# A change to a kernel

A Trainium2 kernel in raw Bass. Each change is traced through the code before it is run; then its result is given, and at the end why.

## The inputs

From the reference program:

~~~python
kernel_name = 'mk_gnn_ffn_d4_gnn_r8_9f68f3'
~~~

The reference program's inputs, by name, type and shape:

~~~text
x: float32 [2500, 256]
src: int32 [80000]
dst: int32 [80000]
L0_gnn_W_l: float32 [256, 256]
L0_gnn_W_r: float32 [256, 256]
L0_gnn_b_r: float32 [256]
L0_ffn_Wr: float32 [256, 8]
L0_ffn_br: float32 [8]
L0_ffn_W1: float32 [8, 256, 512]
L0_ffn_b1: float32 [8, 512]
L0_ffn_W2: float32 [8, 512, 256]
L0_ffn_b2: float32 [8, 256]
L0_ffn_gamma: float32 [256]
L0_ffn_beta: float32 [256]
L1_gnn_W: float32 [256, 256]
L1_gnn_b: float32 [256]
L1_gnn_gamma: float32 [256]
L1_gnn_beta: float32 [256]
L1_ffn_router_w1: float32 [256, 128]
L1_ffn_router_b1: float32 [128]
L1_ffn_router_w2: float32 [128, 6]
L1_ffn_router_b2: float32 [6]
L1_ffn_expert_w1: float32 [6, 256, 256]
L1_ffn_expert_b1: float32 [6, 256]
L1_ffn_expert_w2: float32 [6, 256, 256]
L1_ffn_expert_b2: float32 [6, 256]
L1_ffn_expert_w3: float32 [6, 256, 256]
L1_ffn_expert_b3: float32 [6, 256]
L2_gnn_W1: float32 [256, 1024]
L2_gnn_b1: float32 [1024]
L2_gnn_W2: float32 [1024, 256]
L2_gnn_b2: float32 [256]
L2_ffn_gamma: float32 [256]
L2_ffn_beta: float32 [256]
L2_ffn_Wr: float32 [256, 8]
L2_ffn_br: float32 [8]
L2_ffn_W1: float32 [8, 256, 512]
L2_ffn_b1: float32 [8, 512]
L2_ffn_W2: float32 [8, 512, 256]
L2_ffn_b2: float32 [8, 256]
L3_gnn_W: float32 [256, 64]
L3_gnn_Wl: float32 [4, 64]
L3_gnn_Wr: float32 [4, 64]
L3_gnn_b: float32 [64]
L3_ffn_Wr: float32 [256, 8]
L3_ffn_br: float32 [8]
L3_ffn_W1: float32 [8, 256, 256]
L3_ffn_b1: float32 [8, 256]
L3_ffn_g1: float32 [8, 256]
L3_ffn_be1: float32 [8, 256]
L3_ffn_m1: float32 [8, 256]
L3_ffn_v1: float32 [8, 256]
L3_ffn_W2: float32 [8, 256, 256]
L3_ffn_b2: float32 [8, 256]
L3_ffn_g2: float32 [8, 256]
L3_ffn_be2: float32 [8, 256]
L3_ffn_m2: float32 [8, 256]
L3_ffn_v2: float32 [8, 256]
L3_ffn_Wo: float32 [8, 256, 256]
L3_ffn_bo: float32 [8, 256]
~~~

## The kernel

This version passes the check below. Parts that the changes do not touch are left out, as marked.

~~~python
from contextlib import ExitStack
import concourse.bass as bass
from concourse import mybir
F32 = mybir.dt.float32
F32R = mybir.dt.float32r
F16 = mybir.dt.float16
I32 = mybir.dt.int32
ALU = mybir.AluOpType
ACT = mybir.ActivationFunctionType
AX = mybir.AxisListType
P = 128
N = 2500
D = 256
DK = D // P
NT = -(-N // P)
NP = NT * P
BLK = 512
NB = NP // BLK
TB = BLK // P
# ... lines 20 to 37 stand in the diff
Y_SCALE = 2048.0
AGG_SCALE = 2.0 / Y_SCALE
EPS = 1e-5
EXP_TOP = 88.7
BIG = 3.0e38
ds = bass.ds
HEADS, DO = 4, 64
DA = DO + 1
PW = 4 * DA
class Steps:
    def __init__(self, eng, sem, base=0):
        self.eng, self.sem, self.n = eng, sem, base
    def step(self, ins):
        ins.then_inc(self.sem, 1)
        self.n = self.n + 1
    def join(self, ins):
        self.step(ins)
        self.eng.wait_ge(self.sem, self.n)
# ... lines 56 to 60 left out
    return ap.rearrange("(k p) -> p k", p=P)
def phase_setup(nc, m, x, src, dst):
    sem = nc.alloc_semaphore
    main_in, tail_in, edges_in = sem("main_in"), sem("tail_in"), sem("edges_in")
    tail_zeroed, made, dve_own = sem("tail_zeroed"), sem("consts_made"), sem("setup_dve")
    turned, turned_rng, turned_row = sem("edges_turned"), sem("range_turned"), sem("range_row")
    full = N // P
# ... lines 68 to 74 stand in the diff
        nc.sbuf_tensor("bounds", [P, 2, GC, NH], F32) as bounds,
        nc.sbuf_tensor("strip_low", [P, 2, 2], F32) as strip_low,
        nc.sbuf_tensor("column_no", [P, 2, GC, NG], F32) as column_no,
        nc.sbuf_tensor("bounds_row", [P, 2, GC, NG], F32) as bounds_row,
        nc.sbuf_tensor("touch", [P, 3, GC, NG], F32) as touch,
# ... lines 80 to 86 stand in the diff
        @block.sync
        def _(sp):
            sp.dma_start(edge_i[0:NG, 0, :], src.rearrange("(p e) -> p e", p=NG)).then_inc(edges_in, 16)
            sp.dma_start(edge_i[0:NG, 1, :], dst.rearrange("(p e) -> p e", p=NG)).then_inc(edges_in, 16)
            sp.dma_start(m.x[:, 0:full, :], x[0:full * P, :].rearrange("(t p) d -> p t d", p=P)).then_inc(main_in, 16)
            sp.wait_ge(tail_zeroed, 1)
            sp.dma_start(m.x[0:N - full * P, full, :], x[full * P:N, :]).then_inc(tail_in, 16)
            sp.wait_ge(main_in, 16)
            sp.wait_ge(tail_in, 16)
        @block.gpsimd
        def _(pool):
            own = Steps(pool, made)
            pool.memset(m.x[:, full, :], 0.0).then_inc(tail_zeroed, 1)
            own.step(pool.memset(m.ones[:, :], 1.0))
            own.join(pool.memset(m.ident[:, :], 0.0))
            own.join(pool.affine_select(out=m.ident[:, :], in_=m.ident[:, :], compare_op=ALU.not_equal, fill=1.0,
                                        base=0, pattern=[[-1, P]], channel_multiplier=1))
            pool.tensor_scalar(m.half16[:, :], m.ident[:, :], 0.5, None, ALU.mult)
            pool.tensor_scalar(m.one16[:, :], m.ident[:, :], 1.0, None, ALU.mult)
# ... lines 106 to 120 stand in the diff
            own.step(pool.iota(m.part_no[:, :], pattern=[[0, 1]], base=0, channel_multiplier=1,
                               allow_small_or_imprecise_dtypes=True))
        @block.vector
# ... lines 124 to 155 stand in the diff
                own.join(dve.tensor_copy(bounds_row[0:NH, i, :, :],
                                         ps[0:NH, 4 + 2 * i:6 + 2 * i, :, :].rearrange("p b q n -> p (b q) n")[:, 0:GC, 0:NG]))
            low, high = (bounds_row[0:NH, i, :, :].rearrange("p k g -> p (k g)") for i in range(2))
            t0, t1, t2 = (touch[0:NH, i, :, :].rearrange("p k g -> p (k g)") for i in range(3))
            less, more = (column_no[0:NH, i, :, :].rearrange("p k g -> p (k g)") for i in range(2))
            for u in range(2):
                first, last = ends[0:NH, u, 0:1], ends[0:NH, u, 1:2]
                own.join(dve.tensor_scalar(t0, high, strip_low[0:NH, u, 0:1], None, ALU.is_ge))
                own.join(dve.scalar_tensor_tensor(t0, low, strip_low[0:NH, u, 1:2], t0, ALU.is_lt, ALU.mult))
                own.step(dve.tensor_tensor(t1, t0, less, ALU.mult))
                own.join(dve.tensor_tensor(t2, t0, more, ALU.mult))
                own.step(dve.tensor_reduce(first, t1, AX.X, ALU.min))
                own.join(dve.tensor_reduce(last, t2, AX.X, ALU.max))
                own.join(dve.tensor_scalar(first, first, float(NCOL), float(NCOL - 1), ALU.add, ALU.min))
                own.join(dve.tensor_scalar(last, first, 1.0, last, ALU.add, ALU.max))
            dve.sem_inc(turned_rng, 1)
            dve.wait_ge(turned_row, 4)
            span = ends_row[0:1, 0, :]
            own.join(dve.tensor_copy(ends_row[0:1, :, :].rearrange("a i (u t) -> a i u t", u=2),
                                     ps[0:1, 3, :, 0:NH].rearrange("a (i u) t -> a i u t", i=2)))
            own.join(dve.tensor_copy(m.ranges[0:1, :, :].rearrange("a t (i q) -> a i t q", i=2),
                                     ends_row[0:1, :, :].rearrange("a i (t q) -> a i t q", q=QS)))
# ... lines 178 to 205 stand in the diff
                    pe.transpose(ps[0:1, 3, 2 * i + u, 0:NH], ends[0:NH, u, i:i + 1],
                                 m.ident[0:NH, 0:NH]).then_inc(turned_row, 1)
# ... lines 208 to 222 stand in the diff
        nc.sbuf_tensor("row_low", [P, 2, NP], F16) as row_low,
        nc.psum_tensor("count_ps", [P, 4, BLK], F32) as acc,
# ... lines 225 to 285 stand in the diff
                          high[:, u, :, q * WD:(q + 1) * WD], start=False, stop=True,
                          skip_group_check=True).then_inc(rest_mm, 1)
            def turn(t, u, b):
                pe.wait_ge(low_out, t * QS + (QS + 4))
                pe.wait_ge(row_out, t * NB4 + (b + 1))
                for part, v in enumerate((high, low)):
# ... lines 292 to 294 left out
                mm.then_inc(turned, 1)
            def tile(t, u, i, before):
                for q in range(QS):
                    sums(t, q, i)
                    if q:
                        rest(t, u, q - 1)
# ... lines 301 to 312 stand in the diff
            with pe.Fori(1, NT // GT) as g:
                group(g, False)
            rest(NT - 1, 1, QS - 1)
            for b in range(NB4):
                turn(NT - 1, 1, b)
        @block.scalar
        def _(act):
            act.sem_inc(low_out, 4)
            act.sem_inc(row_out, 2)
            def copy_high(t, u, q):
                act.wait_ge(rest_mm, t * QS + (q + 1))
                act.activation(high[:, u, :, q * WD:(q + 1) * WD], acc[:, q % 4, 0:KW].rearrange("p (s d) -> p s d", d=WD),
                               ACT.Copy, scale=0.5).then_inc(high_out, 1)
            def copy_low(t, u, q):
                act.wait_ge(rest_mm, t * QS + (q + 2))
                act.activation(low[:, u, :, q * WD:(q + 1) * WD], acc[:, q % 4, 0:KW].rearrange("p (s d) -> p s d", d=WD),
                               ACT.Copy, scale=0.5).then_inc(low_out, 1)
            def copy_row(t, u, b, stored):
                if b == 0 and stored is not None:
                    act.wait_ge(row_stored[u], stored)
                act.wait_ge(turned, t * NB4 + (b + 1))
                cut = slice(b * BLK, (b + 1) * BLK)
                act.activation(row_high[:, u, cut], tps[:, (u + b) % 2, 0, :], ACT.Copy, accum_out=m.deg_part[:, ds(t, 1), b])
                act.activation(row_low[:, u, cut], tps[:, (u + b) % 2, 1, :], ACT.Copy,
                               accum_out=m.deg_part[:, ds(t, 1), NB4 + b]).then_inc(row_out, 1)
            def tile(t, u, before, stored, row):
                if stored is not None:
                    act.wait_ge(high_stored[u], stored)
                    act.wait_ge(low_stored[u], stored)
                    act.wait_ge(turned, t * NB4 - NB4)
                for q in range(QS):
# ... lines 344 to 346 left out
                    elif before:
                        copy_low(t - 1, 1 - u, QS - 1)
# ... lines 349 to 353 left out
            with act.Fori(0, NT // 2 - 2) as i:
# ... lines 355 to 357 left out
            copy_low(NT - 1, 1, QS - 1)
# ... lines 359 to 361 left out
        def _(sp):
            def flat(v):
                return v.rearrange("p s n -> p (s n)")
            tile = sp.alloc_register("tile_stored")
            need_low, need_row = sp.alloc_register("low_parts"), sp.alloc_register("row_parts")
            sp.reg_mov(tile, 0)
            sp.reg_mov(need_low, QS + 4)
            sp.reg_mov(need_row, NB4 + 2)
            with sp.Fori(0, NT // 2):
                for u in range(2):
                    t = sp.snap(tile)
                    sp.wait_ge(low_out, sp.snap(need_low))
                    sp.dma_start(m.AT_high[ds(t, 1), :, :].rearrange("a p n -> (a p) n"), flat(high[:, u, :, :])
# ... lines 375 to 377 left out
                    sp.wait_ge(row_out, sp.snap(need_row))
# ... lines 379 to 397 left out
def phase_norm(nc, m, name, src, out, outT=None, gamma=None, beta=None, scale=None, finish=None, kept=None):
    sem = nc.alloc_semaphore
    dve_own, want_root, root, ready = (sem(f"{name}_{s}") for s in ("dve", "want_root", "root", "ready"))
    turned, turned_out, affine_in = (sem(f"{name}_{s}") for s in ("turned", "turned_out", "affine_in"))
# ... lines 402 to 414 left out
    with (
        nc.sbuf_tensor(f"{name}_st", [P, NT, 6], F32) as st,
        nc.sbuf_tensor(f"{name}_mean", [P, NT], F32) as mean,
        nc.sbuf_tensor(f"{name}_var", [P, NT], F32) as var,
        nc.sbuf_tensor(f"{name}_tmp", [P, NT], F32) as tmp,
        nc.sbuf_tensor(f"{name}_gb", [P, 2, D], F32) as gb,
        nc.psum_tensor(f"{name}_ps", [P, 4, TB, P], F32) as ps,
        nc.Block() as block,
    ):
# ... lines 424 to 440 left out
        def _(dve):
            own = Steps(dve, dve_own)
            for t in range(NT):
                dve.bn_stats(st[:, t, :], src[:, t, :]).then_inc(dve_own, 1)
            own.n = NT
            dve.wait_ge(dve_own, NT)
# ... lines 447 to 450 left out
            for t in range(NT):
                dve.tensor_scalar(out[:, t, :], src[:, t, :], mean[:, t:t + 1], tmp[:, t:t + 1],
                                  ALU.subtract, ALU.mult).then_inc(ready if gamma is None else plain, 1)
# ... lines 454 to 459 left out
        def _(pool):
            own = Steps(pool, pool_own)
            if gamma is not None:
                pool.wait_ge(affine_in, 32)
                for b in range(PC):
                    pool.wait_ge(plain, (b + 1) * TB)
                    affine(own, pool, b).then_inc(pool_ready, 1)
            if scale is not None:
                for b in range(NB):
                    v = out[:, b * TB:(b + 1) * TB, :]
                    pool.wait_ge(turned, (b + 1) * DK)
                    pool.tensor_tensor(v, v, scale[:, b * TB:(b + 1) * TB].unsqueeze(2).to_broadcast([P, TB, D]), ALU.mult)
        @block.scalar
        def _(act):
            act.wait_ge(want_root, 1)
            act.activation(var[:, :], var[:, :], ACT.Sqrt).then_inc(root, 1)
            if outT is not None:
                for b in range(NB):
                    for k in range(DK):
                        n = b * DK + k
                        act.wait_ge(turned, n + 1)
                        act.activation(outT[:, k, b * BLK:(b + 1) * BLK],
                                       ps[:, n % 4, :, :].rearrange("p q n -> p (q n)"), ACT.Copy).then_inc(turned_out, 1)
        @block.tensor
        def _(pe):
            if outT is not None:
                for b in range(NB):
# ... lines 487 to 492 left out
                    for k in range(DK):
# ... lines 494 to 498 left out
                        mm.then_inc(turned, 1)
def phase_degrees(nc, m):
    sem = nc.alloc_semaphore
    dve_own, root, spread, diag, copied, topped, top_turned = (
        sem(f"deg_{s}") for s in ("dve", "root", "spread", "diag", "copied", "topped", "top_turned"))
    with (
        nc.sbuf_tensor("deg_t", [P, 4, NT], F32) as t4,
        nc.sbuf_tensor("deg_diag", [P, 2, TB, P], F32) as dg,
        nc.sbuf_tensor("deg_top", [P, 2], F32) as top,
        nc.psum_tensor("deg_ps", [P, 2, BLK], F32) as ps,
        nc.psum_tensor("deg_top_ps", [P, BLK], F32) as top_ps,
# ... lines 510 to 537 left out
        def _(act):
            act.wait_ge(dve_own, 6)
            act.activation(t4[:, 1:3, :], t4[:, 1:3, :], ACT.Sqrt).then_inc(root, 1)
            for b in range(NB):
                act.wait_ge(spread, b + 1)
                act.activation(m.dinv_row[:, b * BLK:(b + 1) * BLK], ps[:, b % 2, :], ACT.Copy).then_inc(copied, 1)
        @block.tensor
        def _(pe):
            pe.wait_ge(topped, 1)
            pe.transpose(top_ps[0:1, 0:P], top[:, 0:1], m.ident[:, :]).then_inc(top_turned, 1)
            for b in range(NB):
                pe.wait_ge(diag, b + 1)
                if b >= 2:
                    pe.wait_ge(copied, b - 1)
                pe.matmul(ps[:, b % 2, :], m.ones[:, :], dg[:, b % 2, :, :].rearrange("p q n -> p (q n)"),
                          start=True, stop=True).then_inc(spread, 1)
def phase_transpose_weights(nc, m, mats):
    sem = nc.alloc_semaphore
    loaded, turned, copied = (sem(f"wturn_{s}") for s in ("loaded", "turned", "copied"))
# ... lines 557 to 561 left out
    with (
        nc.sbuf_tensor("wturn_in", [P, len(mats), DK, D], F32) as w_in,
        nc.sbuf_tensor("spare_before", [P, P], F32) as before,
        nc.sbuf_tensor("spare_no", [P, P], F32) as spare_no,
        nc.sbuf_tensor("spare_rows", [P, NT, 2], F32) as row_no,
        nc.sbuf_tensor("spare_flag", [P, NT], F32) as flag,
        nc.sbuf_tensor("spare_scan", [P, 2, FRONT + NT], F32) as scan,
        nc.sbuf_tensor("spare_pick", [P, NT, P], F32) as pick,
        nc.sbuf_tensor("spare_at", [P, 2], F32) as at,
        nc.sbuf_tensor("spare_at_i", [P, 1], I32) as at_i,
        nc.sbuf_tensor("spare_low", [P, 2, NP], F16) as low,
        nc.psum_tensor("wturn_ps", [P, 2, DK, D], F32) as ps,
        nc.psum_tensor("spare_ps", [P, BLK], F32) as sps,
        nc.Block() as block,
    ):
        @block.sync
        def _(sp):
            for i, (w, _o) in enumerate(mats):
                sp.dma_start(w_in[:, i, :, :], rows(w)).then_inc(loaded, 16)
            sp.wait_ge(kept, 1)
            sp.dma_start(m.A_high[NT - 1, first:P, :], low[first:P, 1, :]).then_inc(stored, 16)
            sp.wait_ge(stored, 16)
        @block.gpsimd
        def _(pool):
            own = Steps(pool, consts)
            own.join(pool.memset(before[:, :], 1.0))
            own.step(pool.affine_select(out=before[:, :], in_=before[:, :], compare_op=ALU.is_gt, fill=0.0,
                                        base=0, pattern=[[1, P]], channel_multiplier=-1))
            own.step(pool.iota(spare_no[:, :], pattern=[[1, P]], base=0, channel_multiplier=0,
                               allow_small_or_imprecise_dtypes=True))
            own.step(pool.iota(row_no[:, :, 0], pattern=[[P, NT]], base=0, channel_multiplier=1,
                               allow_small_or_imprecise_dtypes=True))
# ... lines 594 to 619 left out
        def _(dve):
# ... lines 621 to 626 left out
            for i, by in enumerate((1, 2, 4, 8, 16)):
                old, new = scan[:, i % 2, :], scan[:, (i + 1) % 2, :]
# ... lines 629 to 646 left out
def phase_gather(nc, m, name, y, kind, w=None, w_self=None, bias=None):
    sem = nc.alloc_semaphore
# ... lines 649 to 653 left out
    with (
        nc.sbuf_tensor(f"{name}_at", [P, 2, TB, NT, P], F16) as at,
# ... lines 656 to 739 left out
        def _(act):
            for c in range(NB):
                act.activation(y2[:, 0, c * TB:(c + 1) * TB, :], y[:, c * TB:(c + 1) * TB, :], ACT.Copy,
                               scale=Y_SCALE).then_inc(y_high, 1)
            if kind == "keep":
                return
            for b in range(NB):
                act.wait_ge(lin_mm, b)
                if kind == "mean":
                    act.activation(own_x[:, :, :], m.xT[:, :, b * BLK:(b + 1) * BLK], ACT.Copy).then_inc(selfed, 1)
                act.wait_ge(agg_mm, b + 1)
                act.activation(agg[:, :, :], ps[:, :, :], ACT.Copy, scale=AGG_SCALE).then_inc(agg_out, 1)
# ... lines 752 to 780 left out
def softmax_steps(own, dve, exp, lg, top, tmp, T, EX):
    def wide(a):
# ... lines 783 to 789 left out
def top2_picks(own, dve, lg, s, no, T, EX):
    def wide(a):
# ... lines 792 to 807 left out
def top2_steps(own, dve, exp, lg, s, no, wd, T, EX):
    def wide(a):
# ... lines 810 to 815 left out
def weight_views(m, widths):
    flat, at, views = m.xn[:, :, :].rearrange("p t d -> p (t d)"), 0, []
# ... lines 818 to 822 left out
def phase_route(nc, m, name, kind, EX, wr, br, bout, dest, base, wr1=None, br1=None, ahead=None):
    sem = nc.alloc_semaphore
    T = 1 if kind == "mean" else NT
    loaded, dve_own, act_own, want_exp, exped, pe_own, pe_hid, act_hid, w_ready, mixed, added, w_turned = (
# ... lines 827 to 832 left out
        sb = lambda n, shape, dt=F32: ctx.enter_context(nc.sbuf_tensor(f"{name}_{n}", shape, dt))
# ... lines 834 to 850 left out
        block = ctx.enter_context(nc.Block())
# ... lines 852 to 854 left out
        def _(sp):
            sp.dma_start(wr_sb[:, :, :], rows(wr)).then_inc(loaded, 16)
            sp.dma_start(br_sb[:, :], br.partition_broadcast(P)).then_inc(loaded, 16)
            sp.dma_start(bo_sb[0:EX, :], bout).then_inc(loaded, 16)
            if kind == "mlp":
                sp.dma_start(w1_sb[:, :, :], rows(wr1)).then_inc(loaded, 16)
                sp.dma_start(b1_sb[:, :], per_partition(br1), allow_slow_non_contiguous=True).then_inc(loaded, 16)
            if ahead is not None:
                widths, mats = ahead
                for view, w in zip(weight_views(m, widths), mats):
                    sp.dma_start(view[:, 0, :, :], w(0)).then_inc(ahead_in, 16)
                sp.wait_ge(ahead_in, 16 * len(mats))
# ... lines 867 to 973 left out
def phase_routed(nc, m, name, kind, EX, wr, br, widths, mats, biases, bout, func, RB, held, wr1=None, br1=None):
    sem = nc.alloc_semaphore
    r = Mem()
    r.EX, r.RB, r.held, r.func, r.mats = EX, RB, held, func, mats
    r.NH = NH = len(widths)
# ... lines 979 to 989 left out
    loaded, dve_own, want_exp, exped, logits, pe_hid, act_hid, consts = (
# ... lines 991 to 1004 left out
    with ExitStack() as ctx:
        sb = lambda n, shape, dt=F32: ctx.enter_context(nc.sbuf_tensor(f"{name}_{n}", shape, dt))
# ... lines 1007 to 1011 left out
        with ExitStack() as wctx:
# ... lines 1013 to 1016 left out
            with ExitStack() as rctx:
# ... lines 1018 to 1037 left out
                lo_no, hi_no, tile_no = rb("lo_no", [P, P], F16), rb("hi_no", [P, NPT], F16), rb("tile_no", [P, 2 * NT], F16)
                many, ends_e = rb("many", [P, EX, MOSTB]), rb("ends_e", [P, EX, EX])
                blocks, end_b, base = (rb(n, [P, EX]) for n in ("blocks", "end_b", "base"))
                met, met_e = rb("met", [1, NBK, EX]), rb("met_e", [1, NBK])
                at = rb("at", [P, 2, NT])
# ... lines 1043 to 1047 left out
                put, get, off = (rb(n, [P, NPT]) for n in ("put", "get", "off"))
# ... lines 1049 to 1054 left out
                with nc.Block() as block:
# ... lines 1056 to 1077 left out
                    def _(pool):
# ... lines 1079 to 1081 left out
                        own.join(pool.affine_select(out=tri_f[:, :], in_=tri_f[:, :], compare_op=ALU.is_gt, fill=0.0,
                                                    base=0, pattern=[[1, P]], channel_multiplier=-1))
# ... lines 1084 to 1087 left out
                        own.step(pool.affine_select(out=upto[:, :, :], in_=upto[:, :, :], compare_op=ALU.is_ge, fill=0.0,
                                                    base=0, pattern=[[1, EX], [-1, EX]], channel_multiplier=0))
# ... lines 1090 to 1094 left out
                        own.step(pool.iota(trash[:, :], pattern=[[P, NPT]], base=PAIRS + P, channel_multiplier=1,
                                           allow_small_or_imprecise_dtypes=True))
# ... lines 1097 to 1234 left out
def routed_blocks(nc, m, name, r):
    sem = nc.alloc_semaphore
    EX, RT, RB, NBK, NH, FT, KT = r.EX, r.RT, r.RB, r.NBK, r.NH, r.FT, r.KT
# ... lines 1238 to 1243 left out
    turned, x_high, x_low, y_mm, y_out = (sem(f"{name}_{s}") for s in ("turned", "x_high", "x_low", "y_mm", "y_out"))
# ... lines 1245 to 1261 left out
        sb = lambda n, shape, dt=F32: ctx.enter_context(nc.sbuf_tensor(f"{name}_{n}", shape, dt))
# ... lines 1263 to 1271 left out
            def _(sp):
                def weights(i, b):
                    if b + 2 < NBK:
                        sp.wait_ge(w_low[i], b + 1)
                        r.load_weights(sp, b + 2, i)
                stages(weights, nothing, nothing, nothing)
# ... lines 1278 to 1399 left out
    sem = nc.alloc_semaphore
# ... lines 1401 to 1405 left out
        def _(sp):
            for b in range(NB):
                whole = min(TB, N // P - b * TB)
                for u in range(2):
                    row = u * NP + b * BLK
                    sp.dma_start(pairs[:, u, b * TB:b * TB + whole, :],
                                 pair_y[row:row + whole * P, :].rearrange("(t p) d -> p t d", p=P)).then_inc(got[b], 16)
                    if whole < TB:
                        row += whole * P
                        sp.dma_start(pairs[0:first, u, NT - 1, :], pair_y[row:row + first, :]).then_inc(got[b], 16)
        @block.vector
        def _(dve):
            own = Steps(dve, own_sem)
            for b in range(NB):
                dve.wait_ge(got[b], 64 if b == NB - 1 else 32)
                for u in range(2):
                    for t in range(b * TB, (b + 1) * TB):
                        R = first if t == NT - 1 else P
                        ins = dve.scalar_tensor_tensor(m.x[0:R, t, :], pairs[0:R, u, t, :], pair_w[0:R, u, t:t + 1],
                                                       m.x[0:R, t, :], ALU.mult, ALU.add)
                        own.step(ins)
                    if u == 0:
                        dve.wait_ge(own_sem, own.n)
def phase_experts(nc, m, name, EX, func, widths, mats, biases, dest, weight=None, picked=False, bn=None,
                  loaded=False):
    sem = nc.alloc_semaphore
    NH = len(widths)
# ... lines 1433 to 1447 left out
    with ExitStack() as ctx:
        sb = lambda n, shape, dt=F32: ctx.enter_context(nc.sbuf_tensor(f"{name}_{n}", shape, dt))
# ... lines 1450 to 1469 left out
        block = ctx.enter_context(nc.Block())
        per_pair = 2 * NB
        pairs = EX // 2
        def load_pair(eng, e2):
            for u in range(2):
                e = e2 * 2 + u
                if picked:
# ... lines 1477 to 1479 left out
                    for k in range(FT[0]):
                        at = bass.IndirectOffsetOnAxis(ap=m.w2_rows[:, u, k:k + 1], axis=0)
# ... lines 1482 to 1497 left out
        def low_weights(eng, e2, u, lo, hi=NL):
# ... lines 1499 to 1519 left out
        def _(pool):
            if picked:
                load_pair(pool, 0)
            low_weights(pool, 0, 0, first_low)
            low_weights(pool, 0, 1, 0)
            if pairs > 1:
                with pool.Fori(1, pairs) as e2:
                    for u in range(2):
                        low_weights(pool, e2, u, 0)
# ... lines 1529 to 1714 left out
    sem = nc.alloc_semaphore
# ... lines 1716 to 1718 left out
        def _(sp):
            sp.dma_start(r[:, :], row.partition_broadcast(P)).then_inc(row_in, 16)
        @block.vector
        def _(dve):
            dve.wait_ge(row_in, 16)
            dve.tensor_tensor(m.x[:, :, :], m.x[:, :, :], r[:, :].unsqueeze(1).to_broadcast([P, NT, D]), ALU.add)
def phase_attention(nc, m, W, Wl, Wr, b):
# ... lines 1726 to 1732 left out
    sem = nc.alloc_semaphore
# ... lines 1734 to 1739 left out
    masked, used, plain_a, used_plain, evicted, acc_read, fin_done, exp_done, tail = (
# ... lines 1741 to 1744 left out
    with ExitStack() as ctx:
        def sb(n, shape, dt=F32):
            return ctx.enter_context(nc.sbuf_tensor(f"att_{n}", shape, dt))
# ... lines 1748 to 1754 left out
        acc = sb("acc", [P, max(2 * TB * (GRP + 1) * PW, NT * (2 * DA + H + DA + max(P, 2 * DA)))])
        plain = sb("plain", [P, ARING, BLK], F32R)
        S = sb("masked", [P, RING, BLK], F32R)
        o, fin, neg = sb("o", [P, TB, GRP, DA]), sb("fin", [P, TB, GRP, DO]), sb("neg", [P, TB, GRP, DO])
        rs = sb("rs", [P, 2, TB, GRP])
        ps = ctx.enter_context(nc.psum_tensor("att_ps", [P, 8, BLK], F32))
# ... lines 1761 to 1768 left out
        at = NT * (2 * DA + H + DA)
# ... lines 1770 to 1782 left out
        with nc.Block() as block:
            @block.sync
            def _(sp):
                sp.dma_start(w_sb[:, :, :], rows(W)).then_inc(w_in, 16)
                for i, w in enumerate((Wl, Wr)):
                    sp.dma_start(wlr[:, i, :], w.rearrange("h d -> d h"), allow_slow_non_contiguous=True).then_inc(w_in, 16)
                sp.dma_start(bias[:, :], b.partition_broadcast(P)).then_inc(w_in, 16)
                sp.wait_ge(xl_mm, NB)
                for i in range(4):
                    counts(sp, 0, i)
                sp.wait_ge(el_out, NB)
                sp.dma_start(m.el_row[:, :], el_row).then_inc(el_kept, 16)
                sp.wait_ge(el_kept, 16)
                for it in range(2):
                    lines(sp, it)
            @block.gpsimd
            def _(pool):
                own = Steps(pool, consts)
                own.step(pool.iota(spare_no[:, :], pattern=[[1, P]], base=0, channel_multiplier=0,
                                   allow_small_or_imprecise_dtypes=True))
                pool.tensor_scalar(m.x[:, :, :], m.x[:, :, :], 1.0, None, ALU.subtract)
                for i in range(1, 2 * H, 2):
                    pool.wait_ge(high_done, i + 1)
                    h, k = i // 2, i % 2
                    xh = X[h // GRP][:, :, h % GRP, :]
                    pool.tensor_tensor(xh[:, :, (2 * k + 1) * DA:(2 * k + 2) * DA], part[i % PARTS],
                                       xh[:, :, 2 * k * DA:(2 * k + 1) * DA], ALU.subtract).then_inc(low_done, 1)
# ... lines 1810 to 1843 left out
            def _(act):
# ... lines 1845 to 1853 left out
                for i in range(2 * H):
                    act.wait_ge(weighted, i + 1)
                    h, k = i // 2, i % 2
                    act.activation(X[h // GRP][:, :, h % GRP, 2 * k * DA:(2 * k + 1) * DA], part[i % PARTS],
                                   ACT.Copy).then_inc(high_done, 1)
            @block.vector
            def _(dve):
                own = Steps(dve, own_sem)
                def wide(v):
                    return v.unsqueeze(1).to_broadcast([P, NT, H])
                dve.wait_ge(consts, 1)
                dve.tensor_tensor(pick, spare_no[:, :].unsqueeze(1).to_broadcast([P, NT, P]),
                                  m.spare_col[:, :].unsqueeze(2).to_broadcast([P, NT, P]), ALU.is_equal).then_inc(picked, 1)
# ... lines 1867 to 1876 left out
                dve.sem_inc(placed, 1)
# ... lines 1878 to 1893 left out
                dve.sem_inc(ask, 4)
# ... lines 1895 to 1915 left out
        with nc.Block() as block:
            @block.sync
            def _(sp):
                for it in range(1, IT):
                    for i in range(4):
                        seen = (i + 1) * QN
                        sp.wait_ge(masked, (it - 1) * GRP * NT + (GRP - 1) * NT + seen)
                        sp.wait_ge(plain_a, (it - 1) * NT + seen)
                        counts(sp, it, i)
                    if it + 1 < IT:
                        sp.wait_ge(masked, it * GRP * NT)
                        lines(sp, it + 1)
            @block.vector
            def _(dve):
                own = Steps(dve, tail)
                def mask(it, u, t):
# ... lines 1932 to 1937 left out
                    if n >= RING:
                        dve.wait_ge(used, n - RING + 1)
                    dve.scalar_tensor_tensor(S[:, n % RING, :], EL[:, it % 2, u - 1, :], thr[:, t, h:h + 1], A[:, t, :],
                                             ALU.is_gt, ALU.mult).then_inc(masked, 1)
                def finish(it):
# ... lines 1943 to 1960 left out
                    dve.sem_inc(acc_read, 1)
# ... lines 1962 to 1995 left out
            def _(act):
                def evict(it, u):
# ... lines 1998 to 2002 left out
                    else:
                        act.wait_ge(used, it * GRP * NT + u * NT)
                    act.activation(sums[:, it % 2, :, u, :], ps[:, n % 2 * TB:(n % 2 + 1) * TB, 0:PW], ACT.Copy).then_inc(evicted, 1)
# ... lines 2006 to 2008 left out
                for it in range(IT):
                    for t in range(NT):
# ... lines 2011 to 2014 left out
                        act.activation(plain[:, n % ARING, :], A[:, t, :], ACT.Copy).then_inc(plain_a, 1)
# ... lines 2016 to 2025 left out
            def _(pe):
                for it in range(IT):
                    g = it // NB
                    for u in range(GRP + 1):
# ... lines 2030 to 2032 left out
                        for t in range(NT):
# ... lines 2034 to 2038 left out
                            else:
                                k = it * GRP * NT + (u - 1) * NT + t
                                pe.wait_ge(masked, k + 1)
                                side, done = S[:, k % RING, :], used
# ... lines 2043 to 2052 left out
        def _(sp):
            sp.dma_start(out[0:full * P, :].rearrange("(t p) d -> p t d", p=P), m.x[:, 0:full, :]).then_inc(stored, 16)
            sp.dma_start(out[full * P:N, :], m.x[0:N - full * P, full, :]).then_inc(stored, 16)
            sp.wait_ge(stored, 32)
def program(nc, i, out, upto=99):
    m = Mem()
    m.A_high, m.A_low = (nc.dram_tensor(f"counts_{n}", (NT, P, NP), F16, kind="Internal").ap() for n in ("high", "low"))
    m.el_row = nc.dram_tensor("att_el_row", (4, NP), F32, kind="Internal").ap()
    m.AT_high, m.AT_low = (nc.dram_tensor(f"counts_t_{n}", (NT, P, NP), F16, kind="Internal").ap() for n in ("high", "low"))
    with ExitStack() as ctx:
        def sb(name, shape, dt=F32):
            return ctx.enter_context(nc.sbuf_tensor(name, shape, dt))
        m.x = sb("x_tok", [P, NT, D])
        m.xT = sb("x_feat", [P, DK, NP])
        m.ident, m.ones = sb("ident", [P, P]), sb("ones", [P, P])
        m.zeros16, m.half16 = sb("zeros16", [P, P], F16), sb("half16", [P, P], F16)
# ... lines 2069 to 2081 stand in the diff
        m.w1_rows, m.w2_rows = sb("w1_rows", [P, 2, DK], I32), sb("w2_rows", [P, 2, FH // P], I32)
        def token_tiles(name):
            tiles = ctx.enter_context(ExitStack())
            m.xn, m.o = (tiles.enter_context(nc.sbuf_tensor(f"{name}_tok", [P, NT, D], F32)) for name in (f"{name}xn", f"{name}o"))
            return tiles
        turned = ctx.enter_context(ExitStack())
# ... lines 2088 to 2095 stand in the diff
            turned.close()
            live.append(token_tiles("later_"))
        def without_tiles(name, phase, *args):
            live.pop().close()
            phase(nc, m, *args)
            live.append(token_tiles(name))
        def expert_mats(*ws):
            return [lambda e, w=w: w[ds(e, 1), :, :].rearrange("a (k p) n -> p (a k) n", p=P) for w in ws]
        def expert_bias(*bs):
            return [lambda e, b=b: b[ds(e, 1), :].rearrange("a (k p) -> p (a k)", p=P) for b in bs]
# ... lines 2106 to 2155 left out
def kernel(**inputs):
# ... lines 2157 to 2162 left out
    for name, value in inputs.items():
        a = _np.ascontiguousarray(value)
        arrays[f"in_{name}"] = a
        views[name] = nc.dram_tensor(f"in_{name}", a.shape, _mybir.dt.from_np(a.dtype), kind="ExternalInput").ap()
# ... lines 2167 to 2170 left out
~~~

## The check

Each version is built for the chip and then run in the instruction-level simulator with its race detector on. The run must end, and the outputs must be finite and agree with the reference within bounds. A version can fail by a data race, a semaphore race, a deadlock, NaN or inf, wrong values, a read of memory that it has not written, or a refusal by the build. The simulator fills memory that was never written with NaN and refuses most reads of bytes that still belong to an earlier tile.

## Change 1, to the kernel above

~~~diff
--- before.py
+++ after.py
@@ -20,18 +20,19 @@
 E = 80000
 GC = 5
 NG = E // (GC * P)
-HALF = NP // 2
 NCOL = E // P
 UN = 4
 SR = 8
-GT = 2
+GT = 4
+LOT = 32
+LOW = -2048
+NUMBERS = 4096
 NCOLP = NCOL + UN
 WD = 16
 QS = P // WD
 NS = NP // WD
 KW = WD * NT
 TURNS = (2, 3, 4, 5, 6)
-MOST = NS * (-(-NCOL // UN))
 FAR = 6.0e4
 FH = 512
 EXACT16 = 2048.0
@@ -68,7 +69,7 @@
     NH = NS // 2
     with (
         nc.sbuf_tensor("edge_i", [P, 2, GC * P], I32) as edge_i,
-        nc.sbuf_tensor("edge_b", [P, 2, GC * P], I32) as edge_b,
+        nc.sbuf_tensor("edge_b", [P, 5, GC * P], I32) as edge_b,
         nc.sbuf_tensor("edge_f", [P, 2, GC * P], F32) as edge_f,
         nc.sbuf_tensor("edge_t", [P, 2, GC * P], F32) as edge_t,
         nc.sbuf_tensor("key_ends", [P, 2, GC], F32) as key_ends,
@@ -80,7 +81,6 @@
         nc.sbuf_tensor("ends", [P, 2, 2], F32) as ends,
         nc.sbuf_tensor("ends_row", [1, 2, NS], F32) as ends_row,
         nc.sbuf_tensor("span_i", [1, NS], I32) as span_i,
-        nc.sbuf_tensor("sum_row", [1, 2, 2 * NS], F32) as sum_row,
         nc.psum_tensor("turn_ps", [P, 8, 4, P], F32) as ps,
         nc.Block() as block,
     ):
@@ -106,15 +106,12 @@
             pool.tensor_scalar(m.less2_16[:, :], m.ident[:, :], -2.0, None, ALU.mult)
             for u in range(2):
                 for i in range(2):
-                    own.step(pool.iota(strip_low[:, u, i:i + 1], pattern=[[0, 1]], base=KW * (u * NH + i) - HALF,
-                                       channel_multiplier=KW, allow_small_or_imprecise_dtypes=True))
+                    own.step(pool.iota(strip_low[:, u, i:i + 1], pattern=[[0, 1]], base=WD * (u * NH + i),
+                                       channel_multiplier=WD, allow_small_or_imprecise_dtypes=True))
             for i, base in enumerate((-NCOL, 1)):
                 own.step(pool.iota(column_no[:, i, :, :], pattern=[[1, GC], [GC, NG]], base=base, channel_multiplier=0,
                                    allow_small_or_imprecise_dtypes=True))
-            own.step(pool.memset(m.strip_off[:, :, 0], 0.0))
-            own.step(pool.iota(m.strip_off[:, :, 1], pattern=[[-KW, NS]], base=0, channel_multiplier=0,
-                               allow_small_or_imprecise_dtypes=True))
-            own.step(pool.iota(m.src_no[:, :], pattern=[[1, NP]], base=-HALF, channel_multiplier=0,
+            own.step(pool.iota(m.numbers[:, :], pattern=[[1, NUMBERS]], base=LOW, channel_multiplier=0,
                                allow_small_or_imprecise_dtypes=True))
             own.step(pool.iota(m.expert_no[:, :, :], pattern=[[0, NT], [1, 8]], base=-8, channel_multiplier=0,
                                allow_small_or_imprecise_dtypes=True))
@@ -124,32 +121,26 @@
         def _(dve):
             own = Steps(dve, dve_own)
             dve.memset(m.zeros16[:, :], 0.0)
-            dve.memset(m.lo_col[:, NCOL:NCOLP], 0.0)
-            dve.memset(m.key_col[:, NCOL:NCOLP], FAR)
+            dve.memset(m.edge_col[:, :, NCOL:NCOLP, :], FAR)
             dve.wait_ge(edges_in, 32)
             src_i, dst_i = edge_i[0:NG, 0, :], edge_i[0:NG, 1, :]
-            own.step(dve.tensor_scalar(edge_b[0:NG, 0, :], src_i, P - 1, None, ALU.bitwise_and))
-            own.step(dve.tensor_scalar(edge_b[0:NG, 1, :], dst_i, WD - 1, None, ALU.bitwise_and))
-            own.step(dve.tensor_copy(edge_t[0:NG, 0, :], src_i))
-            own.join(dve.tensor_copy(edge_t[0:NG, 1, :], dst_i))
-            lo, key = edge_f[0:NG, 0, :], edge_f[0:NG, 1, :]
-            t_src, t_dst = edge_t[0:NG, 0, :], edge_t[0:NG, 1, :]
-            own.step(dve.tensor_copy(lo, edge_b[0:NG, 0, :]))
-            own.step(dve.tensor_copy(key, edge_b[0:NG, 1, :]))
-            own.join(dve.tensor_scalar(t_dst, t_dst, float(NT), -float(HALF), ALU.mult, ALU.add))
-            own.step(dve.tensor_tensor(t_src, t_src, lo, ALU.subtract))
-            own.join(dve.scalar_tensor_tensor(t_dst, key, -float(NT - 1), t_dst, ALU.mult, ALU.add))
-            own.join(dve.scalar_tensor_tensor(key, t_src, float(WD) / P, t_dst, ALU.mult, ALU.add))
-            by_column = key.rearrange("p (k e) -> p k e", k=GC)
+            dst_f, key_f = edge_t[0:NG, 0, :], edge_t[0:NG, 1, :]
+            lot, lane, tile, place, group = (edge_b[0:NG, i, :] for i in range(5))
+            own.join(dve.tensor_copy(dst_f, dst_i))
+            by_column = dst_f.rearrange("p (k e) -> p k e", k=GC)
             own.step(dve.tensor_reduce(key_ends[0:NG, 0, :], by_column, AX.X, ALU.min))
             own.join(dve.tensor_reduce(key_ends[0:NG, 1, :], by_column, AX.X, ALU.max))
-            own.join(dve.tensor_copy(bounds[0:NG, :, :, :].rearrange("p i k t -> p (i k) t"),
+            own.step(dve.tensor_copy(bounds[0:NG, :, :, :].rearrange("p i k t -> p (i k) t"),
                                      key_ends[0:NG, :, :].rearrange("p i k -> p (i k)").unsqueeze(2).to_broadcast(
                                          [NG, 2 * GC, NH])))
-            dve.wait_ge(turned, 2 * GC)
-            for i, col in enumerate((m.lo_col, m.key_col)):
-                own.step(dve.tensor_copy(col[:, 0:NCOL].rearrange("p (g k) -> p k g", k=GC),
-                                         ps[:, 2 * i:2 * i + 2, :, :].rearrange("p b q n -> p (b q) n")[:, 0:GC, 0:NG]))
+            own.step(dve.tensor_scalar(lot, dst_i, (LOT - 1) * WD, (P // WD).bit_length() - 1, ALU.bitwise_and, ALU.logical_shift_left))
+            own.step(dve.tensor_scalar(lane, src_i, P - 1, None, ALU.bitwise_and))
+            own.step(dve.tensor_scalar(tile, src_i, (P // WD).bit_length() - 1, -WD, ALU.logical_shift_right, ALU.bitwise_and))
+            own.step(dve.tensor_scalar(place, dst_i, WD - 1, None, ALU.bitwise_and))
+            own.join(dve.tensor_scalar(group, dst_i, (LOT * WD).bit_length() - 1, None, ALU.logical_shift_right))
+            own.step(dve.scalar_tensor_tensor(edge_f[0:NG, 0, :], lot, float(LOW), lane, ALU.add, ALU.add))
+            own.join(dve.scalar_tensor_tensor(key_f, group, float(KW), tile, ALU.mult, ALU.add))
+            own.step(dve.scalar_tensor_tensor(edge_f[0:NG, 1, :], place, float(LOW), key_f, ALU.add, ALU.add))
             dve.wait_ge(made, 9)
             dve.wait_ge(turned_rng, 2 * GC)
             for i in range(2):
@@ -178,28 +169,27 @@
             own.join(dve.tensor_tensor(span, ends_row[0:1, 1, :], ends_row[0:1, 0, :], ALU.subtract))
             own.join(dve.tensor_scalar(span, span, float(UN - 1), None, ALU.add))
             own.join(dve.tensor_copy(span_i[0:1, :], span))
-            own.join(dve.tensor_scalar(span_i[0:1, :], span_i[0:1, :], UN.bit_length() - 1, None, ALU.arith_shift_right))
-            own.join(dve.tensor_copy(span, span_i[0:1, :]))
-            own.step(dve.memset(sum_row[0:1, :, 0:NS], 0.0))
-            own.join(dve.tensor_copy(sum_row[0:1, 0, NS:2 * NS], span))
-            for i in range((NS - 1).bit_length()):
-                old, new = sum_row[0:1, i % 2, :], sum_row[0:1, (i + 1) % 2, :]
-                own.join(dve.tensor_tensor(new[:, NS:2 * NS], old[:, NS:2 * NS], old[:, NS - (1 << i):2 * NS - (1 << i)], ALU.add))
-            ended = sum_row[0:1, (NS - 1).bit_length() % 2, NS - 1:2 * NS]
-            own.join(dve.tensor_copy(m.unit_at[0:1, :], ended))
+            own.join(dve.tensor_scalar(m.strip_units[0:1, :], span_i[0:1, :], UN.bit_length() - 1, None, ALU.arith_shift_right))
+        @block.scalar
+        def _(act):
+            act.wait_ge(turned, 2 * GC)
+            for i in range(2):
+                act.activation(m.edge_col[:, i, 0:NCOL, :].rearrange("p (g k) d -> p k g d", k=GC),
+                               ps[:, 2 * i:2 * i + 2, :, :].rearrange("p b q n -> p (b q) n")[:, 0:GC, 0:NG].unsqueeze(3)
+                               .to_broadcast([P, GC, NG, 2]), ACT.Copy)
         @block.tensor
         def _(pe):
             pe.wait_ge(made, 3)
-            pe.wait_ge(dve_own, 10)
+            pe.wait_ge(dve_own, 4)
+            for i in range(2):
+                for k in range(GC):
+                    pe.transpose(ps[0:NH, 4 + 2 * i + k // 4, k % 4, 0:NG], bounds[0:NG, i, k, :],
+                                 m.ident[0:NG, 0:NG]).then_inc(turned_rng, 1)
+            pe.wait_ge(dve_own, 12)
             for i in range(2):
                 for k in range(GC):
                     pe.transpose(ps[:, 2 * i + k // 4, k % 4, 0:NG], edge_f[0:NG, i, k * P:(k + 1) * P],
                                  m.ident[0:NG, 0:NG]).then_inc(turned, 1)
-            pe.wait_ge(dve_own, 13)
-            for i in range(2):
-                for k in range(GC):
-                    pe.transpose(ps[0:NH, 4 + 2 * i + k // 4, k % 4, 0:NG], bounds[0:NG, i, k, :],
-                                 m.ident[0:NG, 0:NG]).then_inc(turned_rng, 1)
             pe.wait_ge(turned_rng, 2 * GC + 1)
             for i in range(2):
                 for u in range(2):
@@ -208,15 +198,13 @@
 def phase_counts(nc, m):
     sem = nc.alloc_semaphore
     built, slot_free = sem("onehots_built"), sem("onehots_used")
-    staged = sem("columns_staged")
     high_out, rest_mm, low_out = sem("high_copied"), sem("high_taken"), sem("low_copied")
     turned, row_out = sem("counts_turned"), sem("counts_copied")
     high_stored, low_stored, row_stored = ([sem(f"{n}_stored{u}") for u in range(2)] for n in ("high", "low", "row"))
     NB4 = NT // 4
     with (
-        nc.sbuf_tensor("key_stage", [P, SR, 2, UN, 2], F16) as stage,
-        nc.sbuf_tensor("hot_lo", [P, SR, UN, P], F16) as hot_lo,
-        nc.sbuf_tensor("hot_key", [P, SR, UN, KW], F16) as hot_key,
+        nc.sbuf_tensor("hot_lo", [P, UN, SR, P], F16) as hot_lo,
+        nc.sbuf_tensor("hot_key", [P, UN, SR, KW], F16) as hot_key,
         nc.sbuf_tensor("turn_high", [P, 2, NT, P], F16) as high,
         nc.sbuf_tensor("turn_low", [P, 2, NT, P], F16) as low,
         nc.sbuf_tensor("row_high", [P, 2, NP], F16) as row_high,
@@ -225,61 +213,55 @@
         nc.psum_tensor("cturn_ps", [P, 2, 2, BLK], F32) as tps,
         nc.Block() as block,
     ):
-        lo_no = m.src_no[:, HALF:HALF + P]
-        edge_col = m.dinv_row[:, 0:2 * NCOLP].rearrange("p (i c) -> p i c", i=2)
-        def bounds(eng, t, regs):
-            eng.reg_load(regs, m.ranges[0:1, ds(t, 1), :].rearrange("a t n -> a (t n)"))
-        def slot_of(n):
-            return n & (SR - 1)
-        @block.gpsimd
-        def _(pool):
-            regs = [pool.alloc_register(f"pool_bound{i}") for i in range(2 * QS)]
-            used = pool.alloc_register("units_staged")
-            pool.reg_mov(used, 0)
-            with pool.Fori(0, NT) as t:
-                bounds(pool, t, regs)
-                for q in range(QS):
-                    off = m.strip_off[:, ds(t * QS + q, 1), :].rearrange("p a i -> p (a i)")
-                    off = off.unsqueeze(2).unsqueeze(3).to_broadcast([P, 2, UN, 2])
-                    with pool.Fori(regs[q], regs[QS + q], UN) as c:
-                        n = pool.snap(used)
-                        pool.wait_ge(built, n + 1)
-                        pool.tensor_tensor(stage[:, ds(slot_of(n), 1), :, :, :].rearrange("p a i u d -> p (a i) u d"),
-                                           edge_col[:, :, ds(c, UN)].unsqueeze(3).to_broadcast([P, 2, UN, 2]),
-                                           off, ALU.add).then_inc(staged, 1)
-                        pool.reg_add(used, used, 1)
+        def next_unit(eng, need, at, inside):
+            eng.reg_add(need, need, 1)
+            eng.reg_add(at, at, 1)
+            eng.reg_alu(inside, at, SR - 1, ALU.is_le)
+            eng.reg_alu(at, at, inside, ALU.mult)
+        def unit_registers(eng, name):
+            need, at, inside = (eng.alloc_register(f"{name}_{n}") for n in ("unit", "slot", "inside"))
+            eng.reg_mov(need, 1)
+            eng.reg_mov(at, 0)
+            return need, at, inside
         @block.vector
         def _(dve):
-            dve.sem_inc(built, SR)
-            units = dve.value_load(m.unit_at[0:1, NS:NS + 1], min_val=1, max_val=MOST)
-            def one_hot(out, numbers, wide, key):
-                return dve.tensor_tensor(out.rearrange("p a u (w d) -> p (a u) w d", d=2),
+            regs = [dve.alloc_register(f"dve_bound{i}") for i in range(2 * QS)]
+            need, at, inside = unit_registers(dve, "dve")
+            def one_hot(out, numbers, wide, column):
+                return dve.tensor_tensor(out.rearrange("p u a (w d) -> p (u a) w d", d=2),
                                          numbers.rearrange("p (w d) -> p w d", d=2).unsqueeze(1).to_broadcast(
                                              [P, UN, wide // 2, 2]),
-                                         key.unsqueeze(2).to_broadcast([P, UN, wide // 2, 2]), ALU.is_equal)
-            with dve.Fori(0, units) as n:
-                at = slot_of(n)
-                column = stage[:, ds(at, 1), :, :, :].rearrange("p a i u d -> p (a i) u d")
-                dve.wait_ge(staged, n + 1)
-                dve.wait_ge(slot_free, n + 1)
-                one_hot(hot_lo[:, ds(at, 1), :, :], lo_no, P, column[:, 0, :, :])
-                one_hot(hot_key[:, ds(at, 1), :, :], m.src_no[:, 0:KW], KW, column[:, 1, :, :]).then_inc(built, 1)
+                                         column.unsqueeze(2).to_broadcast([P, UN, wide // 2, 2]), ALU.is_equal)
+            with dve.Fori(0, NS // LOT) as h:
+                for i in range(LOT // QS):
+                    dve.reg_load(regs, m.ranges[0:1, ds(h * (LOT // QS) + i, 1), :].rearrange("a t n -> a (t n)"))
+                    for q in range(QS):
+                        lanes = (i * QS + q) * P
+                        with dve.Fori(regs[q], regs[QS + q], UN) as c:
+                            slot = dve.snap(at, min_val=0, max_val=SR - 1)
+                            dve.wait_ge(slot_free, dve.snap(need))
+                            one_hot(hot_lo[:, :, ds(slot, 1), :], m.numbers[:, lanes:lanes + P], P, m.edge_col[:, 0, ds(c, UN), :])
+                            one_hot(hot_key[:, :, ds(slot, 1), :], m.numbers[:, ds(h * KW, KW)], KW,
+                                    m.edge_col[:, 1, ds(c, UN), :]).then_inc(built, 1)
+                            next_unit(dve, need, at, inside)
         @block.tensor
         def _(pe):
-            regs = [pe.alloc_register(f"pe_unit{i}") for i in range(GT * QS + 1)]
+            regs = [pe.alloc_register(f"strip_units{i}") for i in range(GT * QS)]
+            need, at, inside = unit_registers(pe, "pe")
             pe.sem_inc(slot_free, SR)
             def sums(t, q, i):
                 pe.wait_ge(low_out, t * QS + (q + 1))
-                pe.matmul(acc[:, q % 4, 0:KW], m.zeros16[:, :], m.src_no[:, 0:KW], start=True, stop=False,
+                pe.matmul(acc[:, q % 4, 0:KW], m.zeros16[:, :], m.numbers[:, 0:KW], start=True, stop=False,
                           skip_group_check=True)
-                with pe.Fori(regs[i * QS + q], regs[i * QS + q + 1]) as n:
-                    at = slot_of(n)
-                    pe.wait_ge(built, (n & 0x7FFF) + (SR + 1))
+                with pe.Fori(0, regs[i * QS + q]):
+                    slot = pe.snap(at, min_val=0, max_val=SR - 1)
+                    pe.wait_ge(built, pe.snap(need))
                     for j in range(UN):
-                        mm = pe.matmul(acc[:, q % 4, 0:KW], hot_lo[:, ds(at, 1), j, :].rearrange("p a l -> p (a l)"),
-                                       hot_key[:, ds(at, 1), j, :].rearrange("p a l -> p (a l)"), start=False, stop=False,
+                        mm = pe.matmul(acc[:, q % 4, 0:KW], hot_lo[:, j, ds(slot, 1), :].rearrange("p a l -> p (a l)"),
+                                       hot_key[:, j, ds(slot, 1), :].rearrange("p a l -> p (a l)"), start=False, stop=False,
                                        skip_group_check=True)
                     mm.then_inc(slot_free, 1)
+                    next_unit(pe, need, at, inside)
             def rest(t, u, q):
                 pe.wait_ge(high_out, t * QS + (q + 1))
                 pe.matmul(acc[:, q % 4, 0:KW].rearrange("p (s d) -> p s d", d=WD), m.less2_16[:, :],
@@ -301,12 +283,12 @@
                     elif before:
                         rest(t - 1, 1 - u, QS - 1)
                     else:
-                        pe.matmul(acc[:, q % 4, 0:2], m.zeros16[:, :], m.src_no[:, 0:2], start=False, stop=False,
+                        pe.matmul(acc[:, q % 4, 0:2], m.zeros16[:, :], m.numbers[:, 0:2], start=False, stop=False,
                                   skip_group_check=True).then_inc(rest_mm, 1)
                     if before and q in TURNS:
                         turn(t - 1, 1 - u, TURNS.index(q))
             def group(g, first):
-                pe.reg_load(regs, m.unit_at[0:1, ds(g * (GT * QS), GT * QS + 1)])
+                pe.reg_load(regs, m.strip_units[0:1, ds(g * (GT * QS), GT * QS)])
                 for i in range(GT):
                     tile(g * GT + i, i % 2, i, not first or i > 0)
             group(0, True)
@@ -2069,13 +2051,13 @@
         m.expert_no = sb("expert_no", [P, NT, 8])
         m.part_no = sb("part_no", [P, 1])
         m.ranges = sb("ranges", [1, NT, 2 * QS], I32)
-        m.unit_at = sb("unit_at", [1, NS + 1], I32)
+        m.strip_units = sb("strip_units", [1, NS], I32)
         m.one16, m.less2_16 = sb("one16", [P, P], F16), sb("less2_16", [P, P], F16)
         m.deg_part = sb("deg_part", [P, NT, 2 * (NT // 4)])
         m.has_low = sb("has_low", [1, 1], I32)
         m.deg, m.inv_count, m.dinv_loop, m.dinv = (sb(n, [P, NT]) for n in ("deg", "inv_count", "dinv_loop", "dinv"))
         m.dinv_row = sb("dinv_row", [P, NP])
-        m.lo_col, m.key_col = m.dinv_row[:, 0:NCOLP], m.dinv_row[:, NCOLP:2 * NCOLP]
+        m.edge_col = m.dinv_row[:, 0:2 * NCOLP].bitcast(F16).rearrange("p (i c d) -> p i c d", i=2, d=2)
         m.wd = sb("route_w", [P, NT, 8])
         m.pair_w = sb("pair_w", [P, 2])
         m.spare_col = sb("spare_col", [P, NT])
@@ -2088,8 +2070,7 @@
         m.wl, m.wr, m.wg = (turned.enter_context(nc.sbuf_tensor(n, [P, DK, D], F32)) for n in ("wl_t", "wr_t", "wg_t"))
         tiles = token_tiles("")
         m.xn_rows = nc.dram_tensor("xn_rows", (NP, D), F32, kind="Internal").ap()
-        m.src_no = m.o[:, :, :].rearrange("p t d -> p (t d)")[:, 0:NP // 2].bitcast(F16)
-        m.strip_off = m.o[:, :, :].rearrange("p t d -> p (t d)")[:, NP // 2:NP // 2 + 2 * NS].rearrange("p (s i) -> p s i", i=2)
+        m.numbers = m.o[:, :, :].rearrange("p t d -> p (t d)")[:, 0:NUMBERS // 2].bitcast(F16)
         live = [tiles]
         def drop_turned():
             live.pop().close()
~~~

### Trace

1. Diff hunks in order.
 - Constants: HALF and MOST go. GT is 4, and LOT=32, LOW=-2048, NUMBERS=4096 arrive. Derived values: NT=20, NP=2560, NG=125, NCOL=625, NCOLP=629, NS=160, KW=320.
 - `edge_b` grows from 2 to 5 planes; `sum_row` goes.
 - Pool iotas: `strip_low` now steps WD; `strip_off` and `src_no` are replaced by `m.numbers`.
 - DVE: new key arithmetic in `edge_b`, `edge_f`, `edge_t`; its copy out of `ps` banks 0 to 3 is removed, along with `dve.wait_ge(turned, 2 * GC)`.
 - The unit prefix sum becomes `m.strip_units`. A new ScalarE block copies `ps` into `m.edge_col`. The PE transposes bounds first.
 - phase_counts: the Pool block, `stage` and `staged` go; DVE reads `m.edge_col`; slots and counts move to registers; the hot buffers become [P, UN, SR, ..].
 - program: `strip_units`, the F16 `edge_col` view of `dinv_row`, and `numbers` in `m.o`.

2. Are the new keys right? `lot` = (dst & 496) << 3 = 128*(strip mod 32). Adding LOW and `lane` gives the value of `numbers` at 128*(strip mod 32)+lane, at most index 4095. DVE uses `lanes = (i * QS + q) * P` with strip = 32h+8i+q, which matches. `tile` = (src >> 3) & -16 = 16*(src//128), `group` = dst >> 9 = h, and the key index is 320h+16*tile_no+place. Its largest value is 4*320+304+15 = 1599. All values lie in -2048..2047, exact in F16. Padding is 6.0e4, which equals none of them. The keys hold; how the builder encodes the -16 mask is not printed.

3. Do the DVE counts match the PE waits? The steps are: copy 1, min 2, max 3, bounds 4, lot 5, lane 6, tile 7, place 8, group 9, edge_f0 10, key_f 11, edge_f1 12. PE waits 4 before reading `bounds` and 12 before reading `edge_f`. The joins at 1, 3, 9 and 11 each precede the op that reads those results. The `made` sequence is 3 for ident, 7 after `strip_low`, 9 after `column_no`; `dve.wait_ge(made, 9)` still covers both.

4. Strip bounds: they are now over raw dst, and `strip_low` = 16*(80u+p+i). The test max dst >= low and min dst < next low selects the same columns. The padded columns do not enter the bounds.

5. Who reads banks 0 to 3 now? `turn_ps` is [P, 8, 4, P] F32, so each index of dim 1 is one 2 KiB bank. For i=1, k=4 the PE writes `ps[:, 2 * i + k // 4, k % 4, 0:NG]` = `ps[:, 3, 0, 0:125]`. ScalarE, after `act.wait_ge(turned, 2 * GC)`, reads `ps[:, 2 * i:2 * i + 2, ...]` cut to 0:GC. For i=1 that covers four slots of bank 2 and slot 0 of bank 3.

6. Who writes bank 3 next? The PE, with `pe.transpose(ps[0:1, 3, 2 * i + u, 0:NH], ends...)`. Its first trip, i=0 and u=0, writes partition 0, bank 3, slot 0, columns 0 to 79. Those are bytes that the ScalarE read at i=1 also takes (partition 0, columns 0 to 124). Is the write held until ScalarE has read? The only wait in front is `pe.wait_ge(turned_rng, 2 * GC + 1)`. Its eleventh increment is `dve.sem_inc(turned_rng, 1)`.

7. Does DVE reach that increment only after ScalarE? Its waits on the way are `edges_in`, its own `dve_own`, `made` 9 and `turned_rng` 10. None is set by ScalarE. The two ACT activations carry no `then_inc` at all, so no engine can wait on them inside this block. Before the change, DVE itself waited for `turned` 10 and copied banks 0 to 3. It then joined on `own` and only afterwards incremented `turned_rng`, so the reuse was ordered. Removing that copy removed the edge.

8. Could another path order it? PE to ScalarE runs through `turned`, one way only. A long DVE chain of reductions and compares makes ScalarE likely to finish first in time, but time is no dependency. The DVE read of `ps[0:1, 3, :, 0:NH]` after `turned_row` 4 is likewise unordered with the ScalarE read of the same bank. The Trainium skill's PSUM page says two engines in one bank and quadrant at once collide, reads against reads included, and that guarding must be by semaphore. The hunk prints the PE block entirely between the two transposing loops, so no hidden wait stands there. This is a finding.

9. phase_counts, slots: `at` goes 0,1,..,7; at 8, `inside` is 0 and `at` returns to 0. `need` starts at 1. `slot_free` starts at 8, so DVE unit 0 needs 1 and unit 8 needs 9, meaning one freed slot. `built` starts at 0 and unit 0 on PE needs 1; the old extra SR went with the Pool. Unit 8 rewrites slot 0 only after the matmul of unit 0. The ring closes.

10. Trip counts: DVE runs ceil((last-first)/4) units. PE runs `strip_units` = (last-first+3)>>2, the same. With span 1 both give 1; with 625 both give 157. `ds(g * (GT * QS), GT * QS)` at g=4 covers 128 to 159 of 160. Fori(1, 5) with four tiles each gives tiles 4 to 19, and `i % 2` keeps the parity of t.

11. Who writes the new names? `numbers` is written by the Pool iota over 4096 F16 = 2048 F32 columns of the 5120 in `m.o`. `edge_col` is 2*629*2 = 2516 F16 = 1258 F32: columns 0 to 624 by ScalarE, 625 to 628 by the DVE memset, disjoint. `strip_units` is written whole by the last DVE op. No unwritten read appears.

12. Build: PE now allocates 32+3 registers, against 17 before, plus loop and snap registers. The register limit is not printed and the Trainium skill does not state it. ScalarE may read PSUM, and the F16 output goes to SBUF, which is legal. `hot_lo` and `hot_key` keep their size.

13. Weighing: the arithmetic, ring and counts hold. The unordered pair is the ScalarE read of bank 3 slot 0 against the PE transpose into partition 0 of the same slot. It exists whatever the data and lies in the first phase. A register refusal is possible but unsupported by any printed line. The forecast is a data race reported on `turn_ps`.

Verdict before the run: it fails with a data race (chance of passing: 8 in 100).

### Result

The version failed with a data race.

~~~text
PsumBankConflict: PSUM bank conflict (core 0): PE WRITE(turn_ps) and the earlier Activation READ(turn_ps) both use PSUM bank 3, partitions 0-31, and nothing orders them: the earlier instruction is Activation instruction #2 and engine PE is only synchronized with Activation instructions through #0.
Prior Instruction I-154 : ACT Activation out=[dt.float16@dinv_row_set+1258:[[5120, 128], [2, 5], [10, 125], [1, 2]]] in=[dt.float32@turn_ps_set+1024:[[4096, 128], [128, 5], [1, 125], [0, 2]], 0, 1, 0] func=ActivationFunctionType.Copy 
Current Instruction I-181 :  PE Matmult wait:S[range_turned]>=11 out=[dt.float32@turn_ps_set+1536:[[4096, 1], [1, 80]]] in=[dt.float32@ident_set:[[128, 80], [1, 80]], dt.float32@ends_set:[[4, 80], [1, 1]]] start_tensor_calc=True stop_tensor_calc=True is_transpose=True tile_size=(128, 32) tile_position=(0, 0)  update:S[range_row]++1
~~~

## Trying a fix

Steps 5 to 8 found this. I-154 is the ScalarE copy with i=1, whose input at +1024 covers banks 2 and 3. I-181 is the transpose with i=0, u=0 at +1536, bank 3, held only by `range_turned` >= 11. PE knows ScalarE through #0, not #2. The repair lets PE wait for the copies.

~~~diff
--- before.py
+++ after.py
@@ -66,4 +66,5 @@
     tail_zeroed, made, dve_own = sem("tail_zeroed"), sem("consts_made"), sem("setup_dve")
     turned, turned_rng, turned_row = sem("edges_turned"), sem("range_turned"), sem("range_row")
+    edges_out = sem("edges_copied_out")
     full = N // P
     NH = NS // 2
@@ -177,5 +178,5 @@
                 act.activation(m.edge_col[:, i, 0:NCOL, :].rearrange("p (g k) d -> p k g d", k=GC),
                                ps[:, 2 * i:2 * i + 2, :, :].rearrange("p b q n -> p (b q) n")[:, 0:GC, 0:NG].unsqueeze(3)
-                               .to_broadcast([P, GC, NG, 2]), ACT.Copy)
+                               .to_broadcast([P, GC, NG, 2]), ACT.Copy).then_inc(edges_out, 1)
         @block.tensor
         def _(pe):
@@ -192,4 +193,5 @@
                                  m.ident[0:NG, 0:NG]).then_inc(turned, 1)
             pe.wait_ge(turned_rng, 2 * GC + 1)
+            pe.wait_ge(edges_out, 2)
             for i in range(2):
                 for u in range(2):
~~~

Both copies now count, and PE waits for 2 before it touches bank 3 again; the DVE read of that bank follows through `turned_row`. ScalarE waits only for the ten `turned` transposes, which PE issues earlier, so no cycle arises. The remaining risk is a second fault in the rewritten `phase_counts`, whose ring and trip counts held in steps 9 and 10. A pass is likely. Chance of passing: 85 in 100.

The patched version passed the check.

The run confirms that `edges_out` at 2 orders the four transposes after both ScalarE copies, and that nothing else in this version fails the check; the patched version was not run on a chip. The patch cures the fault and keeps all of the change. It gives up the overlap of those transposes with the ScalarE copies; writing them to a bank that ScalarE does not read would be another place to mend.

## Why change 1 failed

The rule comes from the Trainium skill's PSUM page: two engines on one bank and quadrant must be ordered by semaphore. By that page an overlap on a chip raises `PSUM_COLLISION` and can spoil the read, and a late read would also take overwritten keys. Whether the two would meet in time on a chip is not run. Before the change, DVE's own copy and join stood ahead of `dve.sem_inc(turned_rng, 1)` and protected the bank.

The trace in hindsight. The forecast was right. Steps 5 to 7 decided it, and they hold. Step 8's remark that DVE's bank 3 read is also unordered with ScalarE holds; in the patched version that read is ordered through `turned_row`, since PE now waits for ScalarE before the transposes. Step 12 left the register limit open; this version ran in the simulator, so the build did not refuse it. Step 8's view that ScalarE would "likely" finish first is a guess about timing. The patched version keeps the key arithmetic, the slot registers and `strip_units`, so their doubts are closed for the check's inputs.

To carry over. When a PSUM copy moves to another engine, list each later access, read or write, that another engine makes to a bank and quadrant it reads, including the spill into the last bank, and check that each such access is held, directly or through other engines' waits, until the new reader has finished.
